# A change to a kernel

A Trainium2 kernel in raw Bass. Each change is traced through the code before it is run; then its result is given, and at the end why.

## The inputs

The reference program's inputs, by name, type and shape:

~~~text
dense_ctx: float32 [2048, 16]
ids: int32 [2048, 32]
tbl_0: float32 [12500, 16]
tbl_1: float32 [1000, 16]
tbl_2: float32 [1250, 16]
tbl_3: float32 [1000, 16]
tbl_4: float32 [1000, 16]
tbl_5: float32 [12500, 16]
tbl_6: float32 [1250, 16]
tbl_7: float32 [125000, 16]
tbl_8: float32 [125000, 16]
tbl_9: float32 [12500, 16]
tbl_10: float32 [12500, 16]
tbl_11: float32 [1000, 16]
tbl_12: float32 [1250, 16]
tbl_13: float32 [125000, 16]
tbl_14: float32 [1250, 16]
tbl_15: float32 [125000, 16]
tbl_16: float32 [1250, 16]
tbl_17: float32 [125000, 16]
tbl_18: float32 [1000, 16]
tbl_19: float32 [1250, 16]
tbl_20: float32 [1250, 16]
tbl_21: float32 [1250, 16]
tbl_22: float32 [1250, 16]
tbl_23: float32 [1000, 16]
tbl_24: float32 [1000, 16]
tbl_25: float32 [1250, 16]
tbl_26: float32 [12500, 16]
tbl_27: float32 [125000, 16]
tbl_28: float32 [12500, 16]
tbl_29: float32 [125000, 16]
tbl_30: float32 [125000, 16]
tbl_31: float32 [125000, 16]
W_top1: float32 [512, 512]
b_top1: float32 [512]
W_top2: float32 [512, 256]
b_top2: float32 [256]
W_top3: float32 [256, 1]
~~~

## The kernel

This version passes the check below.

~~~python
from contextlib import ExitStack
import concourse.bass as bass
from concourse import mybir
P = 128
B, F, D = 2048, 32, 16
N_DENSE, H1, H2 = 16, 512, 256
N_PAIRS = F * (F - 1) // 2
TILES = B // P
HALF_TILES = TILES // 2
WRAP = F // 2
CHUNK = P // F
CHUNKS = (N_PAIRS + N_DENSE) // P
LAST = N_PAIRS - (CHUNKS - 1) * P
F32 = mybir.dt.float32
BF16 = mybir.dt.bfloat16
F16 = mybir.dt.float16
I32 = mybir.dt.int32
ALU = mybir.AluOpType
ACT = mybir.ActivationFunctionType
AX = mybir.AxisListType
VOCABS = [12500, 1000, 1250, 1000, 1000, 12500, 1250, 125000, 125000, 12500, 12500, 1000, 1250, 125000, 1250, 125000,
          1250, 125000, 1000, 1250, 1250, 1250, 1250, 1000, 1000, 1250, 12500, 125000, 12500, 125000, 125000, 125000]
SMALL = [f for f in range(F) if VOCABS[f] == 1250] + [f for f in range(F) if VOCABS[f] == 1000][:6]
LARGE = [f for f in range(F) if f not in SMALL]
FIELDS = SMALL + LARGE
ROWS = 125
PAIRS = len(SMALL) // 2
PARTS = 3
HALF = 64
SLICES = [VOCABS[SMALL[2 * q]] // ROWS for q in range(PAIRS)]
OWN = [n - 1 for n in SLICES]
MOST = max(SLICES)
LONG = SLICES.count(MOST)
RING = 3
def mlp_input_rows():
    rows = []
    for k in range(1, F // 2 + 1):
        for i in range(F if k < F // 2 else F // 2):
            a, b = sorted((FIELDS[i], FIELDS[(i + k) % F]))
            rows.append(a * (2 * F - a - 1) // 2 + b - a - 1)
    return rows + list(range(N_PAIRS, N_PAIRS + N_DENSE))
def dlrm_tower(nc, dense, ids, small_ids, ids_dram, w1_rows, tables, w1, b1, w2, b2, w3, out):
    with ExitStack() as ctx:
        def sb(name, shape, dt=F32):
            return ctx.enter_context(nc.sbuf_tensor(name, shape, dt))
        def sem(name):
            return ctx.enter_context(nc.semaphore(name))
        emb = sb("emb", [P, TILES, (F + WRAP) * D])
        idx = sb("idx", [P, TILES, F], I32)
        tab = sb("tab", [ROWS, 2 * PAIRS, MOST, D])
        parts = sb("parts", [ROWS, 2, 2, MOST, HALF], BF16)
        row_of_int = sb("row_of_int", [ROWS, 2, MOST], I32)
        row_of = sb("row_of", [ROWS, 2, MOST])
        minus_row = sb("minus_row", [ROWS, 2])
        one = sb("one", [ROWS, 1])
        ids_half = sb("ids_half", [P, 2, 2, B], F16)
        onehot = sb("onehot", [ROWS, RING, 2, B], BF16)
        last_onehot = sb("last_onehot", [ROWS, 2, 2, B], BF16)
        looked_up = sb("looked_up", [P, B], BF16)
        add_parts = sb("add_parts", [P, 2 * D], BF16)
        prod = sb("prod", [P, CHUNKS, P * D])
        ids_int = prod[:, 0:2, :].bitcast(I32)
        ids_rows = prod[0:2 * PAIRS, 2, :].bitcast(I32)
        ids_rows_half = prod[0:2 * PAIRS, 3, 0:B // 2].bitcast(F16)
        z_last = sb("z_last", [P, 2, P])
        zT = sb("zT", [P, 2, CHUNKS, P])
        h1T = sb("h1T", [P, H1 // P, P])
        h2T = sb("h2T", [P, H2 // P, P])
        y = sb("y", [1, B])
        w1_sb = sb("w1_sb", [P, CHUNKS, H1])
        w2_sb = sb("w2_sb", [P, H1 // P, H2])
        w3_sb = sb("w3_sb", [P, H2 // P])
        b1_sb = sb("b1_sb", [P, H1 // P])
        b2_sb = sb("b2_sb", [P, H2 // P])
        rows_sb = sb("rows_sb", [P, CHUNKS], I32)
        ident = sb("ident", [P, P])
        bank = ctx.enter_context(nc.psum_tensor("bank", [P, 8, 512], F32))
        Z_BANK, H1_BANK, H2_BANK, Y_BANK = 0, 2, 4, 6
        LOOK_BANK, SMALL_BANK = 2, 6
        ids_loaded = sem("ids_loaded")
        rows_loaded = sem("rows_loaded")
        w1_loaded = sem("w1_loaded")
        w_loaded = sem("w_loaded")
        dense_loaded = [sem(f"dense_loaded{i}") for i in range(2)]
        ident_zeroed = sem("ident_zeroed")
        ident_ready = sem("ident_ready")
        row_of_made = sem("row_of_made")
        rows_ready = sem("rows_ready")
        add_parts_steps = sem("add_parts_steps")
        tab_cleared = sem("tab_cleared")
        parts_cleared = sem("parts_cleared")
        tab_loaded = [sem(f"tab_loaded{i}") for i in range(2)]
        ids_rows_loaded = sem("ids_rows_loaded")
        ids_rows_converted = sem("ids_rows_converted")
        ids_stored = sem("ids_stored")
        first_ids_loaded = [sem(f"first_ids_loaded{i}") for i in range(2)]
        first_ids = sem("first_ids")
        pair_ids_loaded = [sem(f"pair_ids_loaded{i}") for i in range(2)]
        first_part = sem("first_part")
        second_part = sem("second_part")
        rests = sem("rests")
        onehot_made = sem("onehot_made")
        onehot_used = sem("onehot_used")
        squared = sem("squared")
        last_made = sem("last_made")
        looked = sem("looked")
        look_copied = sem("look_copied")
        parts_added = sem("parts_added")
        small_copied = sem("small_copied")
        gathered = [sem(f"gathered{i}") for i in range(HALF_TILES)]
        prod_ready = sem("prod_ready")
        turned = sem("turned")
        last_prod = sem("last_prod")
        z_last_ready = sem("z_last_ready")
        z_copied = sem("z_copied")
        h1_ready = sem("h1_ready")
        h1_done = sem("h1_done")
        h2_ready = sem("h2_ready")
        h2_done = sem("h2_done")
        y_ready = sem("y_ready")
        y_copied = sem("y_copied")
        stored = sem("stored")
        dense_v = dense.rearrange("(t p) m -> p t m", p=P)
        def own_before(q):
            return OWN[0] * q if not isinstance(q, int) else sum(OWN[:q])
        def tile_turned(t):
            return (CHUNKS - 1) * (t + 2)
        def ring_place(q, c):
            return (c + (sum(OWN[LONG:q]) if isinstance(q, int) and q > LONG else 0)) % RING
        block = ctx.enter_context(nc.Block())
        @block.sync
        def _(sp):
            def load_table(i, loaded):
                n = SLICES[i // 2]
                sp.dma_start(tab[:, i, 0:n, :].rearrange("p c d -> p (c d)"),
                             tables[SMALL[i]].rearrange("(p c) d -> p (c d)", c=n)).then_inc(loaded, 16)
            def load_pair_ids(q, slot):
                sp.dma_start(ids_half[:, slot, :, :].rearrange("p i b -> p (i b)"),
                             ids_dram[bass.ds(q, 1), :].to_broadcast([P, 2 * B])).then_inc(pair_ids_loaded[slot], 16)
            for i in range(2):
                load_table(i, tab_loaded[0])
            for i in range(2):
                sp.dma_start(ids_int[:, i, :], small_ids[i:i + 1, :].to_broadcast([P, B])
                             ).then_inc(first_ids_loaded[i], 16)
            sp.dma_start(ids_rows, small_ids).then_inc(ids_rows_loaded, 16)
            for i in range(2, 2 * PAIRS):
                load_table(i, tab_loaded[1])
            sp.wait_ge(ids_rows_converted, 1)
            sp.dma_start(ids_dram.rearrange("q (i b) -> (q i) b", i=2), ids_rows_half).then_inc(ids_stored, 16)
            sp.wait_ge(ids_stored, 16)
            load_pair_ids(1, 1)
            sp.dma_start(rows_sb[:], w1_rows).then_inc(rows_loaded, 16)
            for t in range(2):
                sp.dma_start(z_last[:, t, LAST:P], dense_v[:, t, :]).then_inc(dense_loaded[t], 16)
            sp.dma_start(w2_sb[:], w2.rearrange("(c p) n -> p c n", p=P)).then_inc(w_loaded, 16)
            sp.dma_start(w3_sb[:], w3).then_inc(w_loaded, 16)
            sp.dma_start(b1_sb[:], b1).then_inc(w_loaded, 16)
            sp.dma_start(b2_sb[:], b2).then_inc(w_loaded, 16)
            def next_pair_ids(q, slot):
                sp.wait_ge(onehot_made, 2 * own_before(q - 1))
                sp.nop(nofuse=True)
                sp.wait_ge(last_made, 2 * (q - 1))
                sp.nop(nofuse=True)
                load_pair_ids(q, slot)
            with sp.Fori(1, LONG // 2 + 1) as j:
                for slot in range(2):
                    next_pair_ids(2 * j + slot, slot)
            for q in range(LONG + 1, PAIRS):
                next_pair_ids(q, q % 2)
            with sp.Fori(1, TILES // 2) as j:
                for s in range(2):
                    sp.wait_ge(turned, tile_turned(2 * j + s - 2))
                    sp.dma_start(z_last[:, s, LAST:P], dense_v[:, bass.ds(2 * j + s, 1), :]
                                 ).then_inc(dense_loaded[s], 16)
            sp.wait_ge(y_copied, TILES)
            sp.dma_start(out.rearrange("b o -> o b"), y[:]).then_inc(stored, 16)
            sp.wait_ge(stored, 16)
        @block.gpsimd
        def _(pool):
            nc.gpsimd.memset(ident[:], 0.0).then_inc(ident_zeroed, 1)
            pool.wait_ge(ident_zeroed, 1)
            nc.gpsimd.affine_select(out=ident[:], in_=ident[:], compare_op=ALU.not_equal, fill=1.0, base=0,
                                    pattern=[[-1, P]], channel_multiplier=1).then_inc(ident_ready, 1)
            nc.gpsimd.memset(one[:], 1.0)
            for k, n in enumerate((SLICES[0], SLICES[-1])):
                nc.gpsimd.iota(row_of_int[:, k, :], pattern=[[1, MOST]], base=0, channel_multiplier=n
                               ).then_inc(row_of_made, 1)
            nc.gpsimd.memset(add_parts[:], 0.0).then_inc(add_parts_steps, 1)
            for k in range(PARTS):
                pool.wait_ge(add_parts_steps, k + 1)
                v = add_parts[:].rearrange("p (t d) -> p t d", t=2)
                nc.gpsimd.affine_select(out=v, in_=v, compare_op=ALU.not_equal, fill=1.0, base=-k * D,
                                        pattern=[[-HALF, 2], [-1, D]], channel_multiplier=1
                                        ).then_inc(add_parts_steps, 1)
            pool.wait_ge(ids_loaded, 16)
            def gather(t):
                s = t % HALF_TILES
                if t >= HALF_TILES:
                    pool.wait_ge(gathered[s], 16 * len(LARGE))
                for pos, f in enumerate(LARGE, WRAP):
                    nc.gpsimd.indirect_dma_start(
                        emb[:, t, pos * D:(pos + 1) * D], None, tables[f],
                        bass.IndirectOffsetOnAxis(ap=idx[:, t, f:f + 1], axis=0)).then_inc(gathered[s], 16)
            for t in range(TILES):
                gather(t)
                if t == 0:
                    pool.wait_ge(rows_loaded, 16)
                    for c in range(CHUNKS):
                        nc.gpsimd.indirect_dma_start(
                            w1_sb[:, c, :], None, w1,
                            bass.IndirectOffsetOnAxis(ap=rows_sb[:, c:c + 1], axis=0)).then_inc(w1_loaded, 16)
        @block.vector
        def _(dve):
            nc.vector.memset(y[:, 1:2], 0.0).then_inc(turned, CHUNKS - 1)
            nc.vector.memset(y[:, 2:3], 0.0).then_inc(z_copied, 2)
            nc.vector.memset(y[:, 3:4], 0.0).then_inc(h1_done, 2)
            nc.vector.memset(y[:, 4:5], 0.0).then_inc(onehot_used, RING)
            nc.vector.memset(tab[:, 2 * LONG:, SLICES[-1]:, :], 0.0).then_inc(tab_cleared, 1)
            nc.vector.memset(parts[:, :, :, :, PARTS * D:], 0.0).then_inc(parts_cleared, 1)
            dve.wait_ge(row_of_made, 2)
            nc.vector.tensor_copy(row_of[:], row_of_int[:]).then_inc(rows_ready, 1)
            for k, n in enumerate((SLICES[0], SLICES[-1])):
                nc.vector.tensor_scalar(minus_row[:, k:k + 1], row_of_int[:, k, n - 1:n], -1.0, None, ALU.mult
                                        ).then_inc(rows_ready, 1)
            def rest_after_first(q, slot):
                dve.wait_ge(first_part, q + 1)
                t = tab[:, bass.ds(2 * q, 2), :, :]
                nc.vector.tensor_tensor(t, t, parts[:, slot, :, :, 0:D], ALU.subtract).then_inc(rests, 1)
            def third_part(q, slot):
                dve.wait_ge(second_part, q + 1)
                nc.vector.tensor_tensor(parts[:, slot, :, :, 2 * D:3 * D], tab[:, bass.ds(2 * q, 2), :, :],
                                        parts[:, slot, :, :, D:2 * D], ALU.subtract).then_inc(rests, 1)
            def onehot_of(q, slot, c, i, n):
                long = 0 if n == MOST else 1
                nc.vector.tensor_scalar(onehot[:, ring_place(q, c), i, :], ids_half[0:ROWS, slot, i, :],
                                        row_of[:, long, c:c + 1], None, ALU.is_equal).then_inc(onehot_made, 1)
            def onehots(q, slot, n, start=0):
                more = not isinstance(q, int) or q < PAIRS - 1
                for c in range(start, n - 1):
                    dve.wait_ge(onehot_used, own_before(q) + c + 1)
                    for i in range(2):
                        onehot_of(q, slot, c, i, n)
                    if more and c == n // 2 - 1:
                        rest_after_first(q + 1, 1 - slot)
                    if more and c == n - 2:
                        third_part(q + 1, 1 - slot)
            rest_after_first(0, 0)
            for i in range(2):
                dve.wait_ge(first_ids_loaded[i], 16)
                nc.vector.tensor_copy(ids_half[:, 0, i, :], ids_int[:, i, :]).then_inc(first_ids, 1)
                if i == 0:
                    third_part(0, 0)
                    dve.wait_ge(rows_ready, 3)
                dve.wait_ge(first_ids, i + 1)
                for c in range(RING):
                    onehot_of(0, 0, c, i, SLICES[0])
            onehots(0, 0, SLICES[0], start=RING)
            with dve.Fori(0, (LONG - 1) // 2) as j:
                dve.wait_ge(pair_ids_loaded[1], 16 * j + 16)
                onehots(2 * j + 1, 1, MOST)
                dve.wait_ge(pair_ids_loaded[0], 16 * j + 16)
                onehots(2 * j + 2, 0, MOST)
            for q in range(LONG, PAIRS):
                dve.wait_ge(pair_ids_loaded[q % 2], 16 * ((q + 1) // 2))
                onehots(q, q % 2, SLICES[q])
            def products(t, c):
                k0 = 1 + c * CHUNK
                ks = CHUNK if c < CHUNKS - 1 else CHUNK - 1
                e = emb[:, bass.ds(t, 1), 0:F * D].to_broadcast([P, ks, F * D])
                w = emb[:, bass.ds(t, 1), k0 * D:(k0 + F) * D].to_broadcast([P, ks, F * D])
                shifted = bass.AP(tensor=w.tensor, offset=w.offset, ap=[w.ap[0], [D, ks], w.ap[2]])
                return nc.vector.tensor_tensor(
                    prod[:, c, 0:ks * F * D].rearrange("p (k x) -> p k x", k=ks), e, shifted, ALU.mult)
            with dve.Fori(0, 2) as half:
                dve.wait_ge(small_copied, 2 * PAIRS - 1 + half)
                for s in range(HALF_TILES):
                    t = half * HALF_TILES + s
                    dve.wait_ge(gathered[s], (half + 1) * 16 * len(LARGE))
                    products(t, CHUNKS - 1)
                    half_way = (CHUNK - 1) * F * D
                    nc.vector.tensor_tensor(prod[:, CHUNKS - 1, half_way:LAST * D],
                                            emb[:, bass.ds(t, 1), 0:F * D // 2].rearrange("p a x -> p (a x)"),
                                            emb[:, bass.ds(t, 1), F * D // 2:F * D].rearrange("p a x -> p (a x)"),
                                            ALU.mult).then_inc(last_prod, 1)
                    dve.wait_ge(turned, 3 * t + 1)
                    products(t, 0).then_inc(prod_ready, 1)
                    dve.wait_ge(last_prod, t + 1)
                    nc.vector.tensor_reduce(z_last[:, s % 2, 0:LAST],
                                            prod[:, CHUNKS - 1, 0:LAST * D].rearrange("p (a d) -> p a d", d=D),
                                            AX.X, ALU.add).then_inc(z_last_ready, 1)
                    dve.wait_ge(turned, 3 * t + 2)
                    products(t, 1).then_inc(prod_ready, 1)
                    dve.wait_ge(turned, 3 * t + 3)
                    products(t, 2).then_inc(prod_ready, 1)
                    dve.wait_ge(z_last_ready, t + 1)
        @block.tensor
        def _(pe):
            def sum_chunk(t, s, c):
                pe.wait_ge(prod_ready, 3 * t + c + 1)
                v = prod[:, c, :].rearrange("p (a d) -> p d a", d=D)
                for d in range(D):
                    mm = nc.tensor.matmul(bank[:, Z_BANK + s % 2, c * P:(c + 1) * P], v[:, d, :], ident[:],
                                          start=(d == 0), stop=(d == D - 1), is_transpose=True)
                mm.then_inc(turned, 1)
            def turn_last(t, s):
                pe.wait_ge(z_last_ready, t + 1)
                pe.wait_ge(dense_loaded[s % 2], (t - s % 2) * 8 + 16)
                c = CHUNKS - 1
                nc.tensor.matmul(bank[:, Z_BANK + s % 2, c * P:(c + 1) * P], z_last[:, s % 2, :], ident[:],
                                 start=True, stop=True, is_transpose=True)
            def layer1(t, place, n):
                pe.wait_ge(h1_done, 4 * t + n + 1)
                for c in range(CHUNKS):
                    mm = nc.tensor.matmul(bank[:, H1_BANK + n % 2, 0:P], w1_sb[:, c, n * P:(n + 1) * P],
                                          zT[:, place, c, :], start=(c == 0), stop=(c == CHUNKS - 1))
                mm.then_inc(h1_ready, 1)
            def layer2(t, m):
                if m == 0:
                    pe.wait_ge(h1_done, 4 * t + 4 + 2)
                for c in range(H1 // P):
                    mm = nc.tensor.matmul(bank[:, H2_BANK + m, 0:P], w2_sb[:, c, m * P:(m + 1) * P],
                                          h1T[:, c, :], start=(c == 0), stop=(c == H1 // P - 1))
                mm.then_inc(h2_ready, 1)
            def layer3(t):
                pe.wait_ge(h2_done, 2 * t + 2)
                for c in range(H2 // P):
                    mm = nc.tensor.matmul(bank[0:1, Y_BANK, 0:P], w3_sb[:, c:c + 1],
                                          h2T[:, c, :], start=(c == 0), stop=(c == H2 // P - 1))
                mm.then_inc(y_ready, 1)
            def tile(t, place):
                mlp = not isinstance(t, int) or t > 0
                pe.wait_ge(z_copied, t + 1)
                sum_chunk(t, place, 0)
                if mlp:
                    pe.wait_ge(z_copied, t + 2)
                    layer1(t - 1, 1 - place, 0)
                    layer1(t - 1, 1 - place, 1)
                turn_last(t, place)
                if mlp:
                    layer1(t - 1, 1 - place, 2)
                    layer1(t - 1, 1 - place, 3)
                sum_chunk(t, place, 1)
                if mlp:
                    layer2(t - 1, 0)
                    layer2(t - 1, 1)
                sum_chunk(t, place, 2)
                if mlp:
                    layer3(t - 1)
            def look_up(q, slot, n):
                pe.wait_ge(rests, 2 * q + 2)
                for c in range(n):
                    if c == n - 1:
                        pe.wait_ge(last_made, 2 * q + 2)
                    elif isinstance(q, int) and q == 0 and c < RING:
                        pe.wait_ge(onehot_made, RING + c + 1)
                    else:
                        pe.wait_ge(onehot_made, 2 * (own_before(q) + c) + 2)
                    for h in range(2):
                        if c == 0 and (not isinstance(q, int) or q > 0):
                            pe.wait_ge(look_copied, 2 * q - 1 + h)
                        for g in (2 * h, 2 * h + 1):
                            for i in range(2):
                                hot = onehot[:, ring_place(q, c), i, :] if c < n - 1 else last_onehot[:, slot, i, :]
                                mm = nc.tensor.matmul(bank[i * HALF:(i + 1) * HALF, LOOK_BANK + g, :],
                                                      parts[:, slot, i, c, :], hot[:, g * 512:(g + 1) * 512],
                                                      start=(c == 0), stop=(c == n - 1))
                        if c == n - 1:
                            mm.then_inc(looked, 1)
                        elif h == 1:
                            mm.then_inc(onehot_used, 1)
                    if c == 1 and (not isinstance(q, int) or q > 0):
                        whole(q - 1)
            def whole(q):
                for h in range(2):
                    pe.wait_ge(look_copied, 2 * q + 1 + h)
                    for t in range(HALF_TILES):
                        mm = nc.tensor.matmul(bank[:, SMALL_BANK + h, t * 2 * D:(t + 1) * 2 * D],
                                              looked_up[:, bass.ts(h * HALF_TILES + t, P)], add_parts[:],
                                              start=True, stop=True)
                    mm.then_inc(parts_added, 1)
            pe.wait_ge(parts_cleared, 1)
            pe.wait_ge(add_parts_steps, 1 + PARTS)
            look_up(0, 0, SLICES[0])
            with pe.Fori(0, (LONG - 1) // 2) as j:
                look_up(2 * j + 1, 1, MOST)
                look_up(2 * j + 2, 0, MOST)
            for q in range(LONG, PAIRS):
                look_up(q, q % 2, SLICES[q])
            whole(PAIRS - 1)
            pe.wait_ge(ident_ready, 1)
            tile(0, 0)
            pe.wait_ge(w1_loaded, 16 * CHUNKS)
            pe.wait_ge(w_loaded, 64)
            with pe.Fori(0, TILES // 2 - 1) as j:
                tile(2 * j + 1, 1)
                tile(2 * j + 2, 0)
            tile(TILES - 1, 1)
            pe.wait_ge(z_copied, TILES + 2)
            for n in range(H1 // P):
                layer1(TILES - 1, 1, n)
            for m in range(H2 // P):
                layer2(TILES - 1, m)
            layer3(TILES - 1)
        @block.scalar
        def _(act):
            def copy_z(t, place):
                act.wait_ge(turned, tile_turned(t))
                nc.scalar.copy(zT[:, place, :, :],
                               bank[:, Z_BANK + place, :].rearrange("p (c b) -> p c b", c=CHUNKS)
                               ).then_inc(z_copied, 1)
            def relu1(t, n):
                act.wait_ge(h1_ready, 4 * t + n + 1)
                nc.scalar.activation(h1T[:, n, :], bank[:, H1_BANK + n % 2, 0:P], ACT.Relu,
                                     bias=b1_sb[:, n:n + 1]).then_inc(h1_done, 1)
            def relu2(t, m):
                act.wait_ge(h2_ready, 2 * t + m + 1)
                nc.scalar.activation(h2T[:, m, :], bank[:, H2_BANK + m, 0:P], ACT.Relu,
                                     bias=b2_sb[:, m:m + 1]).then_inc(h2_done, 1)
            def copy_y(t):
                act.wait_ge(y_ready, t + 1)
                act.nop(nofuse=True)
                nc.scalar.copy(y[0:1, bass.ts(t, P)], bank[0:1, Y_BANK, 0:P]).then_inc(y_copied, 1)
            def tile(t, place):
                for n in range(H1 // P):
                    relu1(t - 1, n)
                for m in range(H2 // P):
                    relu2(t - 1, m)
                copy_z(t, place)
                copy_y(t - 1)
            def first(q, slot):
                nc.scalar.copy(parts[:, slot, :, :, 0:D], tab[:, bass.ds(2 * q, 2), :, :]).then_inc(first_part, 1)
            def second(q, slot):
                nc.scalar.copy(parts[:, slot, :, :, D:2 * D], tab[:, bass.ds(2 * q, 2), :, :]
                               ).then_inc(second_part, 1)
            def square(q, slot, i, long):
                nc.scalar.activation(last_onehot[:, slot, i, :], ids_half[0:ROWS, slot, i, :], ACT.Square,
                                     bias=minus_row[:, long:long + 1]).then_inc(squared, 1)
            def last_hot(q, slot, i):
                act.wait_ge(squared, 2 * q + i + 1)
                nc.scalar.activation(last_onehot[:, slot, i, :], last_onehot[:, slot, i, :], ACT.Relu,
                                     bias=one[:], scale=-1.0).then_inc(last_made, 1)
            def small_to_emb(q):
                for h in range(2):
                    act.wait_ge(parts_added, 2 * q + h + 1)
                    act.nop(nofuse=True)
                    for k in (0, F * D):
                        c = nc.scalar.copy(
                            emb[:, h * HALF_TILES:(h + 1) * HALF_TILES, bass.ds(2 * D * q + k, 2 * D)],
                            bank[:, SMALL_BANK + h, 0:HALF_TILES * 2 * D].rearrange("p (t x) -> p t x", t=HALF_TILES))
                    c.then_inc(small_copied, 1)
            def ahead(q, slot, ids_count, long):
                first(q, slot)
                act.wait_ge(pair_ids_loaded[slot], ids_count)
                square(q, slot, 0, long)
                square(q, slot, 1, long)
                last_hot(q, slot, 0)
                act.wait_ge(rests, 2 * q + 1)
                last_hot(q, slot, 1)
                second(q, slot)
            def copy_looked(q):
                for h in range(2):
                    act.wait_ge(looked, 2 * q + h + 1)
                    nc.scalar.copy(looked_up[:, h * B // 2:(h + 1) * B // 2].rearrange("p (g b) -> p g b", g=2),
                                   bank[:, LOOK_BANK + 2 * h:LOOK_BANK + 2 * h + 2, :]).then_inc(look_copied, 1)
            def pair(q, slot, ids_count, long):
                ahead(q + 1, 1 - slot, ids_count, long)
                small_to_emb(q - 1)
                copy_looked(q)
            act.dma_start(idx[:], ids.rearrange("(t p) f -> p t f", p=P)).then_inc(ids_loaded, 16)
            act.wait_ge(tab_loaded[0], 32)
            first(0, 0)
            act.wait_ge(rests, 1)
            second(0, 0)
            act.wait_ge(ids_rows_loaded, 16)
            nc.scalar.copy(ids_rows_half, ids_rows).then_inc(ids_rows_converted, 1)
            act.wait_ge(rows_ready, 3)
            for i in range(2):
                act.wait_ge(first_ids, i + 1)
                square(0, 0, i, 0)
            act.wait_ge(tab_loaded[1], 16 * (2 * PAIRS - 2))
            act.wait_ge(tab_cleared, 1)
            first(1, 1)
            last_hot(0, 0, 0)
            act.wait_ge(rests, 3)
            last_hot(0, 0, 1)
            second(1, 1)
            act.wait_ge(pair_ids_loaded[1], 16)
            square(1, 1, 0, 0)
            square(1, 1, 1, 0)
            last_hot(1, 1, 0)
            last_hot(1, 1, 1)
            copy_looked(0)
            for q in range(1, PAIRS - 1):
                pair(q, q % 2, 16 * ((q + 2) // 2), 0 if q + 1 < LONG else 1)
            small_to_emb(PAIRS - 2)
            copy_looked(PAIRS - 1)
            small_to_emb(PAIRS - 1)
            act.wait_ge(w_loaded, 64)
            copy_z(0, 0)
            with act.Fori(0, TILES // 2 - 1) as j:
                tile(2 * j + 1, 1)
                tile(2 * j + 2, 0)
            tile(TILES - 1, 1)
            for n in range(H1 // P):
                relu1(TILES - 1, n)
            for m in range(H2 // P):
                relu2(TILES - 1, m)
            copy_y(TILES - 1)
def kernel(**inputs):
    import numpy as np
    import concourse.bacc as bacc
    from concourse.bass_utils import run_bass_kernel_spmd
    nc = bacc.Bacc("TRN2", target_bir_lowering=False, num_devices=1)
    arrays = {}
    def given(name, a):
        a = np.ascontiguousarray(a)
        arrays[name] = a
        return nc.dram_tensor(name, a.shape, mybir.dt.from_np(a.dtype), kind="ExternalInput").ap()
    rows = np.array(mlp_input_rows(), np.int32).reshape(CHUNKS, P).T
    tables = [given(f"tbl_{f}", inputs[f"tbl_{f}"]) for f in range(F)]
    assert [inputs[f"tbl_{f}"].shape[0] for f in range(F)] == VOCABS
    small_ids = np.asarray(inputs["ids"]).T[SMALL]
    args = dict(small_ids=given("small_ids", small_ids), dense=given("dense", inputs["dense_ctx"]), ids=given("ids", inputs["ids"]),
                w1_rows=given("w1_rows", rows), tables=tables)
    for short, name in (("w1", "W_top1"), ("w2", "W_top2")):
        args[short] = given(short, inputs[name])
    for short, name in (("b1", "b_top1"), ("b2", "b_top2"), ("w3", "W_top3")):
        args[short] = given(short, np.asarray(inputs[name]).reshape(-1, P).T)
    args["ids_dram"] = nc.dram_tensor("ids_half_dram", (PAIRS, 2 * B), F16, kind="Internal").ap()
    out = nc.dram_tensor("y_out", (B, 1), F32, kind="ExternalOutput").ap()
    dlrm_tower(nc, out=out, **args)
    r = run_bass_kernel_spmd(nc, [arrays], core_ids=[0])
    return r.results[0]["y_out"]
~~~

## The check

Each version is built for the chip and then run in the instruction-level simulator with its race detector on. The run must end, and the outputs must be finite and agree with the reference within bounds. A version can fail by a data race, a semaphore race, a deadlock, NaN or inf, wrong values, a read of memory that it has not written, or a refusal by the build. The simulator fills memory that was never written with NaN and refuses most reads of bytes that still belong to an earlier tile.

## Change 1, to the kernel above

~~~diff
--- before.py
+++ after.py
@@ -28,7 +28,7 @@
 PARTS = 3
 HALF = 64
 SLICES = [VOCABS[SMALL[2 * q]] // ROWS for q in range(PAIRS)]
-OWN = [n - 1 for n in SLICES]
+OWN = [n - (q > 0) for q, n in enumerate(SLICES)]
 MOST = max(SLICES)
 LONG = SLICES.count(MOST)
 RING = 3
@@ -63,6 +63,7 @@
         ids_rows = prod[0:2 * PAIRS, 2, :].bitcast(I32)
         ids_rows_half = prod[0:2 * PAIRS, 3, 0:B // 2].bitcast(F16)
         z_last = sb("z_last", [P, 2, P])
+        z_end = sb("z_end", [P, 2, P])
         zT = sb("zT", [P, 2, CHUNKS, P])
         h1T = sb("h1T", [P, H1 // P, P])
         h2T = sb("h2T", [P, H2 // P, P])
@@ -103,15 +104,20 @@
         onehot_used = sem("onehot_used")
         squared = sem("squared")
         last_made = sem("last_made")
+        second_made = sem("second_made")
         looked = sem("looked")
         look_copied = sem("look_copied")
         parts_added = sem("parts_added")
         small_copied = sem("small_copied")
-        gathered = [sem(f"gathered{i}") for i in range(HALF_TILES)]
+        gathered = [sem(f"gathered{i}") for i in range(2)]
         prod_ready = sem("prod_ready")
         turned = sem("turned")
         last_prod = sem("last_prod")
+        first_last = sem("first_last")
+        first_turned = sem("first_turned")
         z_last_ready = sem("z_last_ready")
+        dense_placed = sem("dense_placed")
+        z_end_ready = sem("z_end_ready")
         z_copied = sem("z_copied")
         h1_ready = sem("h1_ready")
         h1_done = sem("h1_done")
@@ -122,11 +128,13 @@
         stored = sem("stored")
         dense_v = dense.rearrange("(t p) m -> p t m", p=P)
         def own_before(q):
-            return OWN[0] * q if not isinstance(q, int) else sum(OWN[:q])
+            return OWN[0] + OWN[1] * (q - 1) if not isinstance(q, int) else sum(OWN[:q])
+        def last_before(q):
+            return 2 * (q - 1) if not isinstance(q, int) or q <= LONG else 2 * (LONG - 1) + q - LONG
         def tile_turned(t):
             return (CHUNKS - 1) * (t + 2)
         def ring_place(q, c):
-            return (c + (sum(OWN[LONG:q]) if isinstance(q, int) and q > LONG else 0)) % RING
+            return (c + (sum(OWN[:q]) if isinstance(q, int) else OWN[0])) % RING
         block = ctx.enter_context(nc.Block())
         @block.sync
         def _(sp):
@@ -159,13 +167,13 @@
             def next_pair_ids(q, slot):
                 sp.wait_ge(onehot_made, 2 * own_before(q - 1))
                 sp.nop(nofuse=True)
-                sp.wait_ge(last_made, 2 * (q - 1))
-                sp.nop(nofuse=True)
+                if not isinstance(q, int) or q > 2:
+                    sp.wait_ge(last_made, last_before(q - 1))
+                    sp.nop(nofuse=True)
+                if isinstance(q, int) and q - 2 >= LONG:
+                    sp.wait_ge(second_made, q - 1 - LONG)
                 load_pair_ids(q, slot)
-            with sp.Fori(1, LONG // 2 + 1) as j:
-                for slot in range(2):
-                    next_pair_ids(2 * j + slot, slot)
-            for q in range(LONG + 1, PAIRS):
+            for q in range(2, PAIRS):
                 next_pair_ids(q, q % 2)
             with sp.Fori(1, TILES // 2) as j:
                 for s in range(2):
@@ -194,9 +202,9 @@
                                         ).then_inc(add_parts_steps, 1)
             pool.wait_ge(ids_loaded, 16)
             def gather(t):
-                s = t % HALF_TILES
-                if t >= HALF_TILES:
-                    pool.wait_ge(gathered[s], 16 * len(LARGE))
+                s = t % 2
+                if t >= 2:
+                    pool.wait_ge(gathered[s], t // 2 * 16 * len(LARGE))
                 for pos, f in enumerate(LARGE, WRAP):
                     nc.gpsimd.indirect_dma_start(
                         emb[:, t, pos * D:(pos + 1) * D], None, tables[f],
@@ -236,7 +244,8 @@
                                         row_of[:, long, c:c + 1], None, ALU.is_equal).then_inc(onehot_made, 1)
             def onehots(q, slot, n, start=0):
                 more = not isinstance(q, int) or q < PAIRS - 1
-                for c in range(start, n - 1):
+                own = n - 1 if start == 0 else n
+                for c in range(start, own):
                     dve.wait_ge(onehot_used, own_before(q) + c + 1)
                     for i in range(2):
                         onehot_of(q, slot, c, i, n)
@@ -244,6 +253,9 @@
                         rest_after_first(q + 1, 1 - slot)
                     if more and c == n - 2:
                         third_part(q + 1, 1 - slot)
+                if isinstance(q, int) and q >= LONG:
+                    nc.vector.tensor_scalar(last_onehot[:, slot, 1, :], ids_half[0:ROWS, slot, 1, :],
+                                            row_of[:, 1, n - 1:n], None, ALU.is_equal).then_inc(second_made, 1)
             rest_after_first(0, 0)
             for i in range(2):
                 dve.wait_ge(first_ids_loaded[i], 16)
@@ -271,28 +283,54 @@
                 shifted = bass.AP(tensor=w.tensor, offset=w.offset, ap=[w.ap[0], [D, ks], w.ap[2]])
                 return nc.vector.tensor_tensor(
                     prod[:, c, 0:ks * F * D].rearrange("p (k x) -> p k x", k=ks), e, shifted, ALU.mult)
-            with dve.Fori(0, 2) as half:
-                dve.wait_ge(small_copied, 2 * PAIRS - 1 + half)
-                for s in range(HALF_TILES):
-                    t = half * HALF_TILES + s
-                    dve.wait_ge(gathered[s], (half + 1) * 16 * len(LARGE))
-                    products(t, CHUNKS - 1)
-                    half_way = (CHUNK - 1) * F * D
-                    nc.vector.tensor_tensor(prod[:, CHUNKS - 1, half_way:LAST * D],
-                                            emb[:, bass.ds(t, 1), 0:F * D // 2].rearrange("p a x -> p (a x)"),
-                                            emb[:, bass.ds(t, 1), F * D // 2:F * D].rearrange("p a x -> p (a x)"),
-                                            ALU.mult).then_inc(last_prod, 1)
-                    dve.wait_ge(turned, 3 * t + 1)
-                    products(t, 0).then_inc(prod_ready, 1)
-                    dve.wait_ge(last_prod, t + 1)
-                    nc.vector.tensor_reduce(z_last[:, s % 2, 0:LAST],
-                                            prod[:, CHUNKS - 1, 0:LAST * D].rearrange("p (a d) -> p a d", d=D),
-                                            AX.X, ALU.add).then_inc(z_last_ready, 1)
-                    dve.wait_ge(turned, 3 * t + 2)
-                    products(t, 1).then_inc(prod_ready, 1)
-                    dve.wait_ge(turned, 3 * t + 3)
-                    products(t, 2).then_inc(prod_ready, 1)
-                    dve.wait_ge(z_last_ready, t + 1)
+            def last_products(t):
+                products(t, CHUNKS - 1)
+                half_way = (CHUNK - 1) * F * D
+                return nc.vector.tensor_tensor(
+                    prod[:, CHUNKS - 1, half_way:LAST * D],
+                    emb[:, bass.ds(t, 1), 0:F * D // 2].rearrange("p a x -> p (a x)"),
+                    emb[:, bass.ds(t, 1), F * D // 2:F * D].rearrange("p a x -> p (a x)"), ALU.mult)
+            def sum_of(out, c, pairs):
+                return nc.vector.tensor_reduce(out, prod[:, c, 0:pairs * D].rearrange("p (a d) -> p a d", d=D),
+                                               AX.X, ALU.add)
+            def tile(t, place, lands):
+                dve.wait_ge(gathered[place], lands * 16 * len(LARGE))
+                last_products(t).then_inc(last_prod, 1)
+                dve.wait_ge(turned, 3 * t + 1)
+                products(t, 0).then_inc(prod_ready, 1)
+                dve.wait_ge(last_prod, t)
+                sum_of(z_last[:, place, 0:LAST], CHUNKS - 1, LAST).then_inc(z_last_ready, 1)
+                for c in (1, 2):
+                    dve.wait_ge(turned, 3 * t + c + 1)
+                    products(t, c).then_inc(prod_ready, 1)
+                dve.wait_ge(z_last_ready, t)
+            dve.wait_ge(dense_loaded[0], 16)
+            dense_pairs = prod[:, CHUNKS - 1, :].rearrange("p (a d) -> p a d", d=D)[:, LAST:P, 0]
+            nc.vector.tensor_copy(dense_pairs, z_last[:, 0, LAST:P]).then_inc(dense_placed, 1)
+            dve.wait_ge(small_copied, 2 * PAIRS - 1)
+            dve.wait_ge(gathered[0], 16 * len(LARGE))
+            for c in range(CHUNKS - 1):
+                dve.wait_ge(turned, c + 1)
+                products(0, c).then_inc(prod_ready, 1)
+            last_products(0).then_inc(first_last, 1)
+            dve.wait_ge(small_copied, 2 * PAIRS)
+            dve.wait_ge(first_turned, 1)
+            with dve.Fori(0, TILES // 2 - 1) as j:
+                tile(2 * j + 1, 1, j + 1)
+                tile(2 * j + 2, 0, j + 2)
+            t = TILES - 1
+            dve.wait_ge(gathered[1], TILES // 2 * 16 * len(LARGE))
+            last_products(t).then_inc(last_prod, 1)
+            dve.wait_ge(turned, 3 * t + 1)
+            products(t, 0).then_inc(prod_ready, 1)
+            dve.wait_ge(last_prod, t)
+            sum_of(z_last[:, 1, 0:LAST], CHUNKS - 1, LAST).then_inc(z_last_ready, 1)
+            for c in (1, 2):
+                dve.wait_ge(turned, 3 * t + c + 1)
+                products(t, c).then_inc(last_prod, 1)
+            for c in (1, 2):
+                dve.wait_ge(last_prod, t + c)
+                sum_of(z_end[:, c - 1, :], c, P).then_inc(z_end_ready, 1)
         @block.tensor
         def _(pe):
             def sum_chunk(t, s, c):
@@ -302,8 +340,21 @@
                     mm = nc.tensor.matmul(bank[:, Z_BANK + s % 2, c * P:(c + 1) * P], v[:, d, :], ident[:],
                                           start=(d == 0), stop=(d == D - 1), is_transpose=True)
                 mm.then_inc(turned, 1)
+            def sum_first_last():
+                pe.wait_ge(first_last, 1)
+                pe.wait_ge(dense_placed, 1)
+                v = prod[:, CHUNKS - 1, :].rearrange("p (a d) -> p d a", d=D)
+                for d in range(D):
+                    n = P if d == 0 else LAST
+                    mm = nc.tensor.matmul(bank[0:n, Z_BANK, (CHUNKS - 1) * P:], v[:, d, 0:n], ident[:],
+                                          start=(d == 0), stop=(d == D - 1), is_transpose=True)
+                mm.then_inc(first_turned, 1)
+            def turn_end(c):
+                pe.wait_ge(z_end_ready, c)
+                nc.tensor.matmul(bank[:, Z_BANK + 1, c * P:(c + 1) * P], z_end[:, c - 1, :], ident[:],
+                                 start=True, stop=True, is_transpose=True).then_inc(turned, 1)
             def turn_last(t, s):
-                pe.wait_ge(z_last_ready, t + 1)
+                pe.wait_ge(z_last_ready, t)
                 pe.wait_ge(dense_loaded[s % 2], (t - s % 2) * 8 + 16)
                 c = CHUNKS - 1
                 nc.tensor.matmul(bank[:, Z_BANK + s % 2, c * P:(c + 1) * P], z_last[:, s % 2, :], ident[:],
@@ -327,30 +378,33 @@
                     mm = nc.tensor.matmul(bank[0:1, Y_BANK, 0:P], w3_sb[:, c:c + 1],
                                           h2T[:, c, :], start=(c == 0), stop=(c == H2 // P - 1))
                 mm.then_inc(y_ready, 1)
-            def tile(t, place):
-                mlp = not isinstance(t, int) or t > 0
+            def tile(t, place, last=False):
                 pe.wait_ge(z_copied, t + 1)
                 sum_chunk(t, place, 0)
-                if mlp:
-                    pe.wait_ge(z_copied, t + 2)
-                    layer1(t - 1, 1 - place, 0)
-                    layer1(t - 1, 1 - place, 1)
+                pe.wait_ge(z_copied, t + 2)
+                layer1(t - 1, 1 - place, 0)
+                layer1(t - 1, 1 - place, 1)
                 turn_last(t, place)
-                if mlp:
-                    layer1(t - 1, 1 - place, 2)
-                    layer1(t - 1, 1 - place, 3)
-                sum_chunk(t, place, 1)
-                if mlp:
-                    layer2(t - 1, 0)
-                    layer2(t - 1, 1)
-                sum_chunk(t, place, 2)
-                if mlp:
-                    layer3(t - 1)
+                layer1(t - 1, 1 - place, 2)
+                layer1(t - 1, 1 - place, 3)
+                if not last:
+                    sum_chunk(t, place, 1)
+                layer2(t - 1, 0)
+                layer2(t - 1, 1)
+                if not last:
+                    sum_chunk(t, place, 2)
+                layer3(t - 1)
+                if last:
+                    turn_end(1)
+                    turn_end(2)
             def look_up(q, slot, n):
                 pe.wait_ge(rests, 2 * q + 2)
                 for c in range(n):
-                    if c == n - 1:
-                        pe.wait_ge(last_made, 2 * q + 2)
+                    own = c < n - 1 or (isinstance(q, int) and q == 0)
+                    if not own:
+                        pe.wait_ge(last_made, last_before(q + 1))
+                        if n < MOST:
+                            pe.wait_ge(second_made, q - LONG + 1)
                     elif isinstance(q, int) and q == 0 and c < RING:
                         pe.wait_ge(onehot_made, RING + c + 1)
                     else:
@@ -360,7 +414,7 @@
                             pe.wait_ge(look_copied, 2 * q - 1 + h)
                         for g in (2 * h, 2 * h + 1):
                             for i in range(2):
-                                hot = onehot[:, ring_place(q, c), i, :] if c < n - 1 else last_onehot[:, slot, i, :]
+                                hot = onehot[:, ring_place(q, c), i, :] if own else last_onehot[:, slot, i, :]
                                 mm = nc.tensor.matmul(bank[i * HALF:(i + 1) * HALF, LOOK_BANK + g, :],
                                                       parts[:, slot, i, c, :], hot[:, g * 512:(g + 1) * 512],
                                                       start=(c == 0), stop=(c == n - 1))
@@ -368,6 +422,9 @@
                             mm.then_inc(looked, 1)
                         elif h == 1:
                             mm.then_inc(onehot_used, 1)
+                    if c == n - 1 and own:
+                        nc.tensor.matmul(bank[0:HALF, SMALL_BANK, 0:2], parts[:, slot, 0, 0, :], hot[:, 0:2],
+                                         start=True, stop=True).then_inc(onehot_used, 1)
                     if c == 1 and (not isinstance(q, int) or q > 0):
                         whole(q - 1)
             def whole(q):
@@ -388,13 +445,15 @@
                 look_up(q, q % 2, SLICES[q])
             whole(PAIRS - 1)
             pe.wait_ge(ident_ready, 1)
-            tile(0, 0)
+            for c in range(CHUNKS - 1):
+                sum_chunk(0, 0, c)
+            sum_first_last()
             pe.wait_ge(w1_loaded, 16 * CHUNKS)
             pe.wait_ge(w_loaded, 64)
             with pe.Fori(0, TILES // 2 - 1) as j:
                 tile(2 * j + 1, 1)
                 tile(2 * j + 2, 0)
-            tile(TILES - 1, 1)
+            tile(TILES - 1, 1, last=True)
             pe.wait_ge(z_copied, TILES + 2)
             for n in range(H1 // P):
                 layer1(TILES - 1, 1, n)
@@ -436,7 +495,7 @@
                 nc.scalar.activation(last_onehot[:, slot, i, :], ids_half[0:ROWS, slot, i, :], ACT.Square,
                                      bias=minus_row[:, long:long + 1]).then_inc(squared, 1)
             def last_hot(q, slot, i):
-                act.wait_ge(squared, 2 * q + i + 1)
+                act.wait_ge(squared, last_before(q) + i + 1)
                 nc.scalar.activation(last_onehot[:, slot, i, :], last_onehot[:, slot, i, :], ACT.Relu,
                                      bias=one[:], scale=-1.0).then_inc(last_made, 1)
             def small_to_emb(q):
@@ -452,10 +511,11 @@
                 first(q, slot)
                 act.wait_ge(pair_ids_loaded[slot], ids_count)
                 square(q, slot, 0, long)
-                square(q, slot, 1, long)
-                last_hot(q, slot, 0)
+                if not long:
+                    square(q, slot, 1, long)
+                    last_hot(q, slot, 0)
                 act.wait_ge(rests, 2 * q + 1)
-                last_hot(q, slot, 1)
+                last_hot(q, slot, 0 if long else 1)
                 second(q, slot)
             def copy_looked(q):
                 for h in range(2):
@@ -474,28 +534,18 @@
             act.wait_ge(ids_rows_loaded, 16)
             nc.scalar.copy(ids_rows_half, ids_rows).then_inc(ids_rows_converted, 1)
             act.wait_ge(rows_ready, 3)
-            for i in range(2):
-                act.wait_ge(first_ids, i + 1)
-                square(0, 0, i, 0)
             act.wait_ge(tab_loaded[1], 16 * (2 * PAIRS - 2))
             act.wait_ge(tab_cleared, 1)
-            first(1, 1)
-            last_hot(0, 0, 0)
-            act.wait_ge(rests, 3)
-            last_hot(0, 0, 1)
-            second(1, 1)
-            act.wait_ge(pair_ids_loaded[1], 16)
-            square(1, 1, 0, 0)
-            square(1, 1, 1, 0)
-            last_hot(1, 1, 0)
-            last_hot(1, 1, 1)
+            ahead(1, 1, 16, 0)
             copy_looked(0)
+            act.wait_ge(onehot_used, RING + OWN[0])
             for q in range(1, PAIRS - 1):
                 pair(q, q % 2, 16 * ((q + 2) // 2), 0 if q + 1 < LONG else 1)
             small_to_emb(PAIRS - 2)
             copy_looked(PAIRS - 1)
             small_to_emb(PAIRS - 1)
             act.wait_ge(w_loaded, 64)
+            act.wait_ge(first_turned, 1)
             copy_z(0, 0)
             with act.Fori(0, TILES // 2 - 1) as j:
                 tile(2 * j + 1, 1)
~~~

### Trace

1. The diff in order.
 - `OWN` becomes 10 for pair 0, with the others unchanged.
 - New buffer `z_end`.
 - New semaphores `second_made`, `first_last`, `first_turned`, `dense_placed`, `z_end_ready`. `gathered` shrinks to two.
 - `own_before`, `ring_place` and the new `last_before` recount.
 - SP: the pair-id loop is unrolled and its waits altered.
 - Pool: gathers wait two tiles back.
 - DVE: ten ring one-hots for pair 0, `last_onehot` half 1 for the 8-slice pairs, and split first and last tiles.
 - PE: `sum_first_last`, `turn_end`, and a small matmul into bank 6.
 - ACT: squares for pair 0 dropped, one square for the 8-slice pairs, and two new waits.

2. Constants. 1250 occurs ten times and six 1000s are taken, so SLICES = 10×5, 8×3, with LONG 5 and PAIRS 8. OWN = 10,9,9,9,9,7,7,7. `own_before` for ints: 0,10,19,28,37,46,53,60. The symbolic form 10+9(q-1) agrees for q=1..4. `ring_place` symbolic adds 10, and 19, 28, 37 are all 1 mod 3, so it matches. For q=5,6,7 the offsets 46,53,60 give 1,2,0, continuing the ring.

3. Ring reuse. Global one-hot k waits `onehot_used` ≥ k+1. The memset gives 3, so k-2 uses have finished, covering one-hot k-3. Does pair 0 deliver ten uses? Chunks 0..8 increment at h=1. Chunk 9 increments `looked` instead, and the added matmul then increments `onehot_used`. That makes ten.

4. The added matmul: lhsT `parts[:, 0, 0, 0, :]` [125,64], rhs `hot[:, 0:2]`, out `bank[0:HALF, SMALL_BANK, 0:2]`, which is [64,2]. Shapes and operands are legal. Bank 6 is next written by `whole(0)` on PE with `start=True`, and ACT reads only after `parts_added`. It reads `parts` slot 0 after `looked` has fired, so could `first(2,0)` overwrite it? `act.wait_ge(onehot_used, RING + OWN[0])` = 13 stands before `pair(1)`, and 13 is exactly that matmul. DVE's 3 precede every PE increment, because PE first waits `onehot_made`.

5. `onehot_made` totals 20 for pair 0. PE's last wait for q=0, c=9 is 2*9+2=20. The i-major first six use RING+c+1 = 4,5,6, which is right.

6. `last_made` counts: two each for pairs 1..4, one each for 5..7. `last_before(1..8)` = 0,2,4,6,8,9,10,11. PE for q=4 waits 8, for q=5 waits 9, for q=7 waits 11. `squared` has the same totals, so `last_hot(5,1,0)` waits 9, which is pair 5's only square.

7. The DVE half of `last_onehot`: `last_onehot[:, slot, 1, :]` with `row_of[:, 1, 7:8]`, the final slice. Could it overwrite what PE still reads for q-2? Before it, DVE waited `onehot_used` ≥ own_before(q)+7, so PE has used pair q's chunk 3. The Trainium skill's TensorE page says matmuls complete in program order, so pair q-2 is finished. ACT writes only half 0 there. PE waits `second_made` q-4 = 1,2,3.

8. Id slots. Load 2 waits `onehot_made` 20. Pair 0 has no ACT reader left, so omitting `last_made` loses nothing. Load 3 waits 38 and `last_made` 2. Load 6 waits 92 and 8. Load 7 waits 106, 9 and `second_made` 1, covering pair 5's three readers. No reader is missed.

9. Start-up deadlock? ACT `ahead(1,1,16,0)`: `first(1,1)`, then `pair_ids_loaded[1]` 16. SP posts that after `ids_rows_converted`, done earlier on ACT. `rests` 3 comes from DVE at c=4 of pair 0, which needs first_part 2 (done) and PE chunk 1. `second` then frees DVE's `third_part(1,1)` at c=8. After that c=9, PE chunk 9, `looked`, and 13. The chain runs through.

10. Removed ACT waits on `first_ids`: pair 0's squares were their only purpose. `rows_ready` 3 still precedes every square, and `one` is set on Pool ahead of the iotas.

11. Gathers. Each tile adds 256 to `gathered[t % 2]`, and tile t first waits 256*(t//2). DVE waits 256 for tile 0, (j+1)*256 on place 1, (j+2)*256 on place 0, and 2048 for tile 15. Because issuing is gated, no later tile can fill an earlier count.

12. Dense columns in `prod`: a=112..127 at d=0 are elements 1792, 1808, … of chunk 3. `ids_rows_half` uses elements 0..1023, and `last_products` writes 0..1791. There is no overlap. The source is ready by `dense_loaded[0]` 16. SP's reload of that place waits `turned` 6, which follows `prod_ready` from DVE products queued behind the copy.

13. Tile 0. `small_copied` 15 is the first half of emb, and 16 is waited before tile 1. `turned` starts at 3, so the three products go. PE sums chunks 0..2. Does `sum_first_last` read unwritten bytes? It uses n=128 only for d=0, where dense is placed, and n=112 after. Accumulation begins with a start over all 128 rows, and the fp32 transposes add on the first 112. The missing stop on rows 112..127 has no effect on hardware, as the PSUM page says of `last_mm`. `copy_z(0,0)` waits `first_turned`, and `last_products(1)` also waits it.

14. Middle tile t=2: `last_prod` 2, `turned` 7,8,9, `prod_ready` 7,8,9, `z_last_ready` 2. PE waits the same numbers, and dense at (2-0)*8+16=32. The chunk 3 rewrite in tile 3 follows `z_last_ready` 2. z_last place reuse at t needs tile t-2 turned (count 3t), and DVE has waited 3t+1.

15. Tile 15: `last_prod` 15, then 16 and 17 from chunks 1 and 2, and the waits t+1 and t+2 match. The reduces fill `z_end` [128,128] each, and `z_end_ready` 1,2 feed `turn_end`. `turned` ends at 3+45+1+2=51 = tile_turned(15), which `copy_z` waits. PE runs `layer3(14)` before `turn_end`. ACT's relus precede `copy_z`, so no cycle forms. Bank 1 was freed by `z_copied` 16.

16. Space: about 191,300 bytes per partition with `z_end`, against roughly 208 KiB usable.

17. Every count closes. The riskiest new accesses are the extra matmul's read of `parts` slot 0, closed by ACT's wait for 13, and the 112-row accumulation onto a 128-row start, closed by the written-bits rule. A check on that partial group is the remaining doubt. The forecast is that the version passes.

Verdict before the run: it passes the check (chance of passing: 84 in 100).

### Result

The version passed the check.

## Why change 1 passed

A near version failed with a data race:

~~~text
RaceCondition: Single-core race (core 0)
WRITE(parts) without proper synchronization with prior op READ(parts) which is PE instruction #81, but this WRITE is only synchronized with PE instructions through #80.
Prior Instruction I-1493 :  PE Matmult out=[dt.float32@bank_set+3072:[[4096, 64], [1, 2]]] in=[dt.bfloat16@onehot_set+2048:[[12288, 125], [1, 2]], dt.bfloat16@parts_set:[[2560, 125], [1, 64]]] start_tensor_calc=True stop_tensor_calc=True tile_size=(128, 64) tile_position=(0, 0)  update:S[onehot_used]++1
Current Instruction I-2599 : ACT TensorCopy out=[dt.bfloat16@parts_set:[[2560, 125], [64, 20], [1, 16]]] in=[dt.float32@tab_set+640:[[2560, 125], [1, 320]]]  update:S[first_part]++1
~~~

From that version to this one:

~~~diff
--- before.py
+++ after.py
@@ -539,4 +539,5 @@
             ahead(1, 1, 16, 0)
             copy_looked(0)
+            act.wait_ge(onehot_used, RING + OWN[0])
             for q in range(1, PAIRS - 1):
                 pair(q, q % 2, 16 * ((q + 2) // 2), 0 if q + 1 < LONG else 1)
~~~

Pair 0 now takes all ten one-hots from the ring, and PE adds a small matmul after its last look-up. That matmul's result is discarded: `whole(0)` later starts afresh in bank 6. It still reads `parts[:, slot, 0, 0, :]` in slot 0, and it comes after the matmul that raises `looked`.

`copy_looked(0)` waits only for `looked`. ACT then enters `pair(1, ...)`, where `ahead(2, 0, ...)` begins with `first(2, 0)`, a write of slot 0. The added `act.wait_ge(onehot_used, RING + OWN[0])` closes the gap. DVE gives 3, chunks 0 to 8 give 9, and the extra matmul gives the thirteenth.

The near version lacks exactly this wait, and its message names the pair. Pair 0 issues 10 × 4 × 2 = 80 matmuls, so PE #81 is the extra one. Its output offset 3072 is bank 6, and it updates `onehot_used`. I-2599 reads `tab_set+640`, which is pair 2, and writes slot 0 with `first_part`. ACT was ordered only through #80.

The deciding rule comes from the message: a write must be synchronized with the prior read itself, and a wait met by the instruction before it is too early. The kernel before the change has no matmul after `looked` in pair 0, so `looked` sufficed there.

The trace in hindsight. Step 4 decided it: it asked whether `first(2,0)` could overwrite what the extra matmul reads, and closed it with the wait for 13, the line the near version lacks. The pass settles, for the build and simulator, step 17's remaining doubt about the accumulation that starts on 128 rows and continues on 112; its behaviour on a chip is not run.

To carry over. When an instruction is added after the one that signals a buffer's last use, check that whoever rewrites any of its inputs is ordered after the added instruction itself, as here by a wait on its own increment, counted to its exact value.
